# A change to a kernel

A Trainium2 kernel in Tile for eight cores. Each change is traced through the code before it is run; then its result is given, and at the end why.

## The inputs

From the reference program:

~~~python
kernel_name = 'mk_decoder_preln_d1_seqx_r8_5a46d4'
~~~

The reference program's inputs, by name, type and shape, before any split over the cores:

~~~text
x: bfloat16 [32, 128, 128]
ctx_1024: bfloat16 [32, 128, 128]
L0_attn_W_attn: bfloat16 [384, 128]
L0_attn_b_attn: bfloat16 [384]
L0_attn_W_proj: bfloat16 [128, 128]
L0_attn_b_proj: bfloat16 [128]
L0_xattn_Wk: bfloat16 [128, 128]
L0_xattn_Wv: bfloat16 [128, 128]
L0_xattn_bv: bfloat16 [128]
L0_xattn_Wq: bfloat16 [128, 128]
L0_xattn_bq: bfloat16 [128]
L0_xattn_Wo: bfloat16 [128, 128]
L0_xattn_bo: bfloat16 [128]
L0_ffn_router_w: bfloat16 [8, 128]
L0_ffn_w_gate: bfloat16 [8, 128, 256]
L0_ffn_w_up: bfloat16 [8, 128, 256]
L0_ffn_w_down: bfloat16 [8, 256, 128]
L0_ffn_sw_gate: bfloat16 [128, 256]
L0_ffn_sw_up: bfloat16 [128, 256]
L0_ffn_sw_down: bfloat16 [256, 128]
L0_ffn_gate_w: bfloat16 [1, 128]
~~~

## The kernel

This version passes the check below. Parts that the changes do not touch are left out, as marked.

~~~python
import numpy as np
from contextlib import ExitStack
import concourse.bass as bass
import concourse.tile as tile
from concourse import mybir
from concourse.kernels.custom_comms.mesh import tile_mesh_allgather_device
F32 = mybir.dt.float32
I32 = mybir.dt.int32
BF = mybir.dt.bfloat16
FH = mybir.dt.float16
ALU = mybir.AluOpType
ACT = mybir.ActivationFunctionType
AX = mybir.AxisListType
ENG = mybir.EngineType
B, T, C, NH, HD, E, F = 4, 128, 128, 16, 8, 8, 256
G, GB = 2, 2
GT = GB * T
SC1 = float(1.0 / np.sqrt(HD))
SC2 = float(1.0 / np.sqrt(C))
LATE_ROUTER = 7000.0
BEFORE_SILU = 9000.0
RD_LO, RD_HI = 1e-30, 1e28
def input_shard_spec():
    s = (("core_a", "core_b", "hbm"), None, None)
    return {"x": s, "ctx_1024": s}
def _consts():
# ... lines 27 to 31 left out
    frep = np.tile(f.T, (NH, 1)).astype(np.float32)
# ... lines 33 to 44 left out
    def __init__(self, eng, dur, fn, deps, uses):
        self.engs = eng if isinstance(eng, tuple) else (eng,)
        self.durs = dur if isinstance(dur, tuple) else (dur,)
        self.fns = fn if isinstance(fn, tuple) else (fn,)
        self.uses, self.deps = uses, list(dict.fromkeys(d for d in deps if d is not None))
        self.end = self.start = self.prio = None
        self.eng, self.dur, self.fn = self.engs[0], min(self.durs), self.fns[0]
class Psum:
    def __init__(self, pool, tag, shape, dt, name):
        self.args, self.tag, self.pool, self.t, self.users, self.held = (shape, dt, name), tag, pool, None, [], False
        self.last = None
    def __getitem__(self, key):
        if self.t is None:
            shape, dt, name = self.args
            self.t = self.pool.tile(shape, dt, name=name, tag=self.tag)
        return self.t[key]
class Plan:
    HOP = {"PE": 197.0, "ACT": 155.0, "DVE": 165.0, "POOL": 170.0, "DMA": 0.0}
    SAME = {"PE": 3.0, "ACT": 143.0, "DVE": 127.0, "POOL": 130.0, "DMA": 0.0}
    LOOK = 30.0
    SPARE = 1.5
    WARM_AT = 1500.0
    def __init__(self, slots):
        self.ops, self.slots = [], slots
        self.warm_end = self.warm_fn = None
    def op(self, eng, dur, fn, deps=(), uses=(), bias=0.0, after=0.0):
        o = Op(eng, dur, fn, list(deps), list(uses))
        o.bias, o.after, o.idx = bias, after, len(self.ops)
        for u in o.uses:
            u.users.append(o)
        self.ops.append(o)
        return o
# ... lines 77 to 82 left out
        def prio(o):
            if o.prio is None:
                o.prio = o.dur + max([self.HOP[o.eng] * 0.7 + prio(n) for n in succ[o]], default=0.0)
            return o.prio
# ... lines 87 to 156 left out
def kernel(tc: tile.TileContext, ins: dict, outs: list) -> None:
# ... lines 158 to 162 left out
    V, S, PE, GP = nc.vector, nc.scalar, nc.tensor, nc.gpsimd
    with ExitStack() as es:
        P = es.enter_context(tc.tile_pool(name="persist", bufs=1))
        W = es.enter_context(tc.tile_pool(name="work", bufs=2))
        PM = es.enter_context(tc.psum_pool(name="ps_b", bufs=6))
        PA = es.enter_context(tc.psum_pool(name="ps_acc", bufs=1))
        PD = es.enter_context(tc.psum_pool(name="ps_warm", bufs=1))
        def load(eng, shape, dt, src, name):
            t = P.tile(shape, dt, name=name)
            eng.dma_start(out=t[:], in_=src)
            return t
        x_sb = P.tile([128, B, C], BF, name="x_sb")
# ... lines 175 to 179 left out
        ones = P.tile([128, 128], BF, name="ones")
        GP.memset(ones[:], 1.0)
        ih = P.tile([128, 128], FH, name="ih")
        ib = P.tile([128, 128], BF, name="ib")
# ... lines 184 to 190 left out
        wqx = P.tile([128, C + 1], BF, name="wqx")
# ... lines 192 to 199 left out
        rw = P.tile([9, C], BF, name="rw")
        nc.sync.dma_start(out=rw[0:8, :], in_=ins["L0_ffn_router_w"][:])
        nc.sync.dma_start(out=rw[8:9, :], in_=ins["L0_ffn_gate_w"][:])
        wg = P.tile([128, 9, F], BF, name="wg")
        wu = P.tile([128, 9, F], BF, name="wu")
        wd = P.tile([128, 9, 2, C], BF, name="wd")
# ... lines 206 to 208 left out
        nc.sync.dma_start(out=wu[:, 8, :], in_=ins["L0_ffn_sw_up"][:])
        nc.sync.dma_start(out=wd[:, 0:8, :, :], in_=ins["L0_ffn_w_down"][:].rearrange("e (k p) d -> p e k d", p=128))
        nc.sync.dma_start(out=wd[:, 8, :, :], in_=ins["L0_ffn_sw_down"][:].rearrange("(k p) d -> p k d", p=128))
        shf = load(nc.sync, [128, 2 * GB * C], FH, sh_d[:, :], "shf")
        pmat_t = P.tile([128, 2, T // 2], BF, name="pmat_t")
        GP.affine_select(out=pmat_t[:], in_=ones[:].rearrange("k (j p) -> k j p", j=2), pattern=[[-1, 2], [-2, T // 2]],
                         compare_op=ALU.is_equal, fill=0.0, base=0, channel_multiplier=1)
        tri_t = P.tile([128, 2, T // 2], BF, name="tri_t")
# ... lines 217 to 219 left out
        eps = P.tile([128, 1], F32, name="eps")
        V.memset(eps[:], 1e-5)
        vaug = P.tile([128, B, NH, HD + 1], FH, name="vaug")
        V.memset(vaug[:], 1.0)
        v2 = P.tile([128, B, C + 1], BF, name="v2")
# ... lines 225 to 227 left out
        def sb(shape, dt, name):
            return P.tile(shape, dt, name=name)
        def pm_(shape, dt, name):
            return Psum(PM, "b", shape, dt, name)
        PL = Plan({"b": 6, "y": 1, "d": 1})
        lean = [0.0]
        def op1(*a, **k):
            k["bias"] = k.get("bias", 0.0) + lean[0]
            return PL.op(*a, **k)
        op = op1
# ... lines 238 to 244 left out
        def norm(src, srcdep, dst, name, uses=(), eng="DVE", durs=(200, 223), newton=False):
            st, mv, rs = sb([128, 6], F32, "st" + name), sb([128, 2], F32, "mv" + name), sb([128, 1], F32, "rs" + name)
            a = op("DVE", durs[0], lambda: V.bn_stats(out=st[:], in_=src()), [srcdep], uses)
            m = a = op("DVE", 75, lambda: V.bn_aggr(out=mv[:], in_=st[:]), [a])
            if newton:
                ve, t = sb([128, 1], F32, "ve" + name), sb([128, 1], F32, "tn" + name)
                pl = lambda f, a: op("POOL", 148, f, [a], bias=-3000.0)
                a = pl(lambda: GP.tensor_scalar(out=ve[:], in0=mv[:, 1:2], scalar1=1e-5, scalar2=None, op0=ALU.add), a)
                a = pl(lambda: GP.tensor_scalar(out=rs[:].bitcast(I32), in0=ve[:].bitcast(I32), scalar1=-0.5, scalar2=1597463007.0,
                                                op0=ALU.mult, op1=ALU.add), a)
                for _ in range(3):
                    a = pl(lambda: GP.tensor_tensor(out=t[:], in0=rs[:], in1=rs[:], op=ALU.mult), a)
                    a = pl(lambda: GP.tensor_tensor(out=t[:], in0=t[:], in1=ve[:], op=ALU.mult), a)
                    a = pl(lambda: GP.tensor_scalar(out=t[:], in0=t[:], scalar1=-0.5, scalar2=1.5, op0=ALU.mult, op1=ALU.add), a)
                    a = pl(lambda: GP.tensor_tensor(out=rs[:], in0=rs[:], in1=t[:], op=ALU.mult), a)
            else:
                a = op("ACT", 188, lambda: S.activation(out=rs[:], in_=mv[:, 1:2], func=ACT.Ln, bias=eps[:]), [a])
                a = op("ACT", 94, lambda: S.activation(out=rs[:], in_=rs[:], func=ACT.Exp, scale=-0.5), [a])
                exps.append(a)
            E_ = V if eng == "DVE" else GP
            return op(eng, durs[1], lambda: E_.tensor_scalar(out=dst, in0=src(), scalar1=mv[:, 0:1], scalar2=rs[:], op0=ALU.subtract, op1=ALU.mult), [a, m], uses)
        def evac(dst, src, deps, uses, dur=(158, 131), **k):
            return op(("ACT", "DVE"), dur, (lambda: S.copy(out=dst, in_=src()), lambda: V.tensor_copy(out=dst, in_=src())), deps, uses, **k)
        def transp(dst, src, dep, name):
            tp = pm_([128, T], FH, "tp" + name)
            a = op("PE", 70, lambda: PE.transpose(tp[:], src, ih[:]), [dep, did], [tp])
            return evac(dst, lambda: tp[:], [a], [tp])
        exps, lates = [], []
        yb = [Psum(PA, "y", [128, NH, 16], F32, f"y{b}") for b in range(B)]
        wT_ps = pm_([128, 3, C], BF, "wT_ps")
        wT = sb([128, 4, C], BF, "wT")
        a = None
        for i in range(3):
            a = op("PE", 70, lambda i=i: PE.transpose(wT_ps[:, i, :], wat[:, i, :], ib[:]), [dwat, did], [wT_ps])
        owT = evac(wT[:, 0:3, :], lambda: wT_ps[:], [a], [wT_ps], (371, 460))
        qm, kT, xT = [sb([128, 4, T], FH, f"qm{b}") for b in range(B)], [sb([128, T], FH, f"kT{b}") for b in range(B)], [sb([128, T], FH, f"xT{b}") for b in range(B)]
        oq, ok_, ov_ = [None] * B, [None] * B, [None] * B
        def qkv(b):
            xn = sb([128, C], FH, f"xn1_{b}")
            pool = b >= 2
            a = norm(lambda: x_sb[:, b, :], dx[b], xn[:], f"a{b}", eng="POOL" if pool else "DVE", durs=(202, 763 if pool else 223))
            x_ = transp(xT[b][:], xn[:], a, f"a{b}")
            ps = pm_([128, 3, T], F32, f"qkv{b}")
            a = op("PE", 70, lambda: PE.matmul(ps[:, 1], lhsT=wT[:, 1, :], rhs=xT[b][:], start=True, stop=True), [x_, owT], [ps])
            a = op("PE", 70, lambda: PE.matmul(ps[:, 0], lhsT=wT[:, 0, :], rhs=xT[b][:].rearrange("c (p j) -> c j p", j=2), start=True, stop=True), [a], [ps])
            a = op("PE", 70, lambda: PE.matmul(ps[:, 2], lhsT=xT[b][:], rhs=wT[:, 2, :], start=True, stop=True), [a], [ps])
            ok_[b] = op("DVE", 263, lambda: V.scalar_tensor_tensor(out=kT[b][:], in0=ps[:, 1], scalar=batt[:, 1:2], in1=frep, op0=ALU.add, op1=ALU.mult), [a, dcf], [ps])
            oq[b] = op("DVE", 663, lambda: V.scalar_tensor_tensor(out=qm[b][:], in0=ps[:, 0].unsqueeze(1).to_broadcast([128, 4, T]), scalar=batt[:, 0:1], in1=fq,
                                                                  op0=ALU.add, op1=ALU.mult), [a, dcf], [ps])
            ov_[b] = evac(vaug[:, b, :, 0:HD], lambda: ps[:, 2].rearrange("k (h d) -> k h d", h=NH), [a], [ps], (158, 200))
        oav = [None] * B
        def attn(b):
            prev, spss, scores = [], [pm_([128, 4, T], F32, f"s{b}{j}") for j in range(4)], []
            for j0 in range(0, 4, 2):
                def score(j0=j0):
                    for j in (j0, j0 + 1):
                        PE.matmul(spss[j][:], lhsT=kT[b][32 * j:32 * j + 32, :], rhs=qm[b][32 * j:32 * j + 32, :, :], start=True, stop=True)
                scores += [op("PE", 260, score, [oq[b], ok_[b]], spss[j0:j0 + 2])] * 2
            for j in range(4):
                sps = spss[j]
                pt, pm = sb([128, 4, T], BF, f"pt{b}{j}"), sb([128, 4, T], BF, f"pm{b}{j}")
                a = op("ACT", 478, lambda sps=sps, pt=pt: S.activation(out=pt[:], in_=sps[:], func=ACT.Exp, scale=SC1), [scores[j]], [sps])
                exps.append(a)
                a = op(("POOL", "DVE"), (607, 335), (
                    lambda pt=pt, pm=pm: GP.affine_select(
# ... lines 310 to 312 left out
                def av(j=j, pm=pm):
                    for hh in range(4):
                        h = j * 4 + hh
                        PE.matmul(yb[b][:, h, 0:HD + 1], lhsT=pm[:, hh, :], rhs=vaug[:, b, h, :], start=True, stop=True)
                prev.append(op("PE", 110, av, [a, ov_[b]], [yb[b]]))
            oav[b] = prev
        bp4, mb, kpT = sb([1, C], BF, "bp4"), sb([128, 2 * C + 1], BF, "mb"), sb([128, B, T], FH, "kpT")
        ctxT, bk, rwT, bo = sb([128, B + 1, T], BF, "ctxT"), sb([128, B], F32, "bk"), sb([128, 9], BF, "rwT"), sb([128, C], F32, "bo")
        def prep():
            r = {}
# ... lines 323 to 325 left out
            bps = pm_([1, C], F32, "bps")
            a = op("PE", 70, lambda: PE.matmul(bps[:], lhsT=batt[:, 2:3], rhs=wT[:, 3, :], start=True, stop=False), [a], [bps])
            a = op("PE", 70, lambda: PE.matmul(bps[:], lhsT=ones[0:1, 0:1], rhs=bprow[:], start=False, stop=True), [a, drow], [bps])
            r["bp"] = evac(bp4[:], lambda: bps[:], [a], [bps], (158, 198))
            ctp = pm_([128, B + 1, T], BF, "ctp")
            def tps():
                for b in range(B):
                    PE.transpose(ctp[:, b, :], ctx_sb[:, b, :], ib[:])
                PE.transpose(ctp[:, B, :], wox[:], ib[:])
# ... lines 335 to 340 left out
            b2s = pm_([128, C], F32, "b2s")
            a = op("PE", 70, lambda: PE.matmul(b2s[:], lhsT=bvx[:].to_broadcast([128, 128]), rhs=ctxT[:, B, :], start=True, stop=False), [oc], [b2s])
            a = op("PE", 70, lambda: PE.matmul(b2s[:], lhsT=ones[0:1, :], rhs=borow[:], start=False, stop=True), [a, drow], [b2s])
            ob = evac(bo[:], lambda: b2s[:], [a], [b2s], (158, 198))
            kps = pm_([128, B, T], F32, "kps")
# ... lines 346 to 348 left out
            def vm():
                for b in range(B):
                    PE.matmul(v2ps[:, b, :], lhsT=ctxT[:, b, :], rhs=mb[:, C + 1:2 * C + 1], start=True, stop=True)
            a = op("PE", 240, vm, [om], [v2ps])
            r["v"] = op("DVE", 602, lambda: V.tensor_tensor(out=v2[:, :, 0:C], in0=v2ps[:], in1=bo[:].unsqueeze(1).to_broadcast([128, B, C]), op=ALU.add), [a, ob], [v2ps])
            bkps = pm_([128, B + 8], F32, "bkps")
            def bm():
                for b in range(B):
                    PE.matmul(bkps[:, b:b + 1], lhsT=ctxT[:, b, :], rhs=mb[:, C:C + 1], start=True, stop=True)
# ... lines 358 to 362 left out
            return r
        x2 = [sb([128, C], F32, f"x2_{b}") for b in range(B)]
        x2h = [sb([128, C], FH, f"x2h_{b}") for b in range(B)]
        xn3 = [sb([128, C], FH, f"xn3_{b}") for b in range(B)]
        n3T = [sb([128, GB, T], FH, f"n3T_{g}") for g in range(G)]
        D = [sb([128, 9, T], FH, f"D_{b}") for b in range(B)]
        rds = [sb([128, GB, NH + 1], F32, f"rds_{g}") for g in range(G)]
        ch = [{} for _ in range(B)]
        y_, yT_, x1_, xn2_, n2T_, p2_, cw_ = ([sb([128] + sh, dt, f"{n}{b}") for b in range(B)] for n, sh, dt in (
            ("y", [NH, HD], FH), ("yT", [T], FH), ("x1", [C], F32), ("xn2", [C], FH), ("n2T", [T], FH), ("p2", [T], BF), ("cw", [9], FH)))
        mx_, nm_, ez_, dn_, kp_, tl_, gt_ = ([sb([128, w], F32, f"{n}{b}") for b in range(B)] for n, w in (
            ("mx", 8), ("nm", 1), ("ez", 9), ("dn", 2), ("keep", 8), ("tl", 8), ("gt", 1)))
        def chain(b, r):
            g, i, late, c = b // GB, b % GB, b >= GB, ch[b]
            y, yT, x1, xn2, n2T, p2, cw = y_[b], yT_[b], x1_[b], xn2_[b], n2T_[b], p2_[b], cw_[b]
            mx, nm, ez, dn, keep, tl, gt = mx_[b], nm_[b], ez_[b], dn_[b], kp_[b], tl_[b], gt_[b]
            rd = rds[g][:, i, 0:NH]
            a = op("DVE", 165, lambda: V.reciprocal(out=rd, in_=yb[b][:, :, HD]), oav[b], [yb[b]])
            a = op("DVE", 202, lambda: V.tensor_tensor(out=y[:], in0=yb[b][:, :, 0:HD], in1=rd.unsqueeze(2).to_broadcast([128, NH, HD]), op=ALU.mult), [a], [yb[b]])
            x1p = pm_([128, C], F32, f"x1p{b}")
            t = transp(yT[:], y[:].rearrange("q h d -> q (h d)"), a, f"y{b}")
            def res():
                PE.matmul(x1p[:], lhsT=pmat, rhs=x_sb[:, b, :], start=True, stop=False)
                PE.matmul(x1p[:], lhsT=ones[0:1, 0:T], rhs=bp4[:], start=False, stop=False)
            a = op("PE", 125, res, [a, r["bp"]], [x1p])
            a = op("PE", 70, lambda: PE.matmul(x1p[:], lhsT=yT[:], rhs=wT[:, 3, :], start=False, stop=True), [t, a], [x1p])
            n = norm(lambda: x1p[:], a, xn2[:], f"b{b}", [x1p], durs=(198, 319))
            ox1 = evac(x1[:], lambda: x1p[:], [a], [x1p], (158, 198))
            a = transp(n2T[:], xn2[:], n, f"b{b}")
            s2 = pm_([128, T], F32, f"s2_{b}")
            a = op("PE", 70, lambda: PE.matmul(s2[:], lhsT=kpT[:, b, :], rhs=n2T[:], start=True, stop=True), [a, r["k"]], [s2])
            a = op("ACT", 251, lambda: S.activation(out=p2[:], in_=s2[:], func=ACT.Exp, bias=bk[:, b:b + 1], scale=SC2), [a, r["bk"]], [s2])
            exps.append(a)
            o2 = pm_([128, C + 1], F32, f"o2_{b}")
            a = op("PE", 70, lambda: PE.matmul(o2[:], lhsT=p2[:], rhs=v2[:, b, :], start=True, stop=True), [a, r["v"]], [o2])
            rd2 = rds[g][:, i, NH:NH + 1]
            c["rd"] = a = op("DVE", 71, lambda: V.reciprocal(out=rd2, in_=o2[:, C:C + 1]), [a], [o2])
            a = op("DVE", 263, lambda: V.scalar_tensor_tensor(out=x2[b][:], in0=o2[:, 0:C], scalar=rd2, in1=x1[:], op0=ALU.mult, op1=ALU.add), [a, ox1], [o2])
            lean[0] += LATE_ROUTER if late else 0.0
            c["x2h"] = op(("POOL", "ACT"), (230, 170), (lambda: GP.tensor_copy(out=x2h[b][:], in_=x2[b][:]), lambda: S.copy(out=x2h[b][:], in_=x2[b][:])), [a])
            c["xn3"] = a = norm(lambda: x2[b][:], a, xn3[b][:], f"c{b}", durs=(202, 256), newton=b == 3)
            c["n3T"] = a = transp(n3T[g][:, i, :], xn3[b][:], a, f"c{b}")
            lg = pm_([128, 16], F32, f"lg{b}")
            l = op("PE", 20, lambda: PE.matmul(lg[:, 0:9], lhsT=n3T[g][:, i, :], rhs=rwT[:], start=True, stop=True), [a, r["rw"]], [lg])
            m = op("DVE", 73, lambda: V.max(out=mx[:], in_=lg[:, 0:8]), [l], [lg])
            if late:
                a = op("DVE", 70, lambda: V.tensor_scalar(out=nm[:], in0=mx[:, 0:1], scalar1=-0.5, scalar2=None, op0=ALU.mult), [m])
                h = op("ACT", 60, lambda: S.activation(out=gt[:], in_=lg[:, 8:9], func=ACT.Tanh, scale=0.5), [l], [lg])
                a = op("ACT", 151, lambda: S.activation(out=tl[:], in_=lg[:, 0:8], func=ACT.Tanh, scale=0.5, bias=nm[:]), [a], [lg])
                lates.extend([h, a])
                k = op("DVE", 70, lambda: V.tensor_scalar(out=keep[:], in0=tl[:], scalar1=-1.0, scalar2=1.0, op0=ALU.mult, op1=ALU.add), [a])
                k = op("DVE", 75, lambda: V.reciprocal(out=keep[:], in_=keep[:]), [k])
                a = op("DVE", 75, lambda: V.scalar_tensor_tensor(out=ez[:, 0:8], in0=tl[:], scalar=1.0, in1=keep[:], op0=ALU.add, op1=ALU.mult), [k])
                h = op("DVE", 70, lambda: V.tensor_scalar(out=cw[:, 8:9], in0=gt[:], scalar1=0.5, scalar2=0.5, op0=ALU.mult, op1=ALU.add), [h])
            else:
                a = op("DVE", 70, lambda: V.tensor_scalar(out=nm[:], in0=mx[:, 0:1], scalar1=-1.0, scalar2=None, op0=ALU.mult), [m])
                h = op("ACT", 60, lambda: S.activation(out=ez[:, 8:9], in_=lg[:, 8:9], func=ACT.Exp, scale=-1.0), [l], [lg])
                a = op("ACT", 151, lambda: S.activation(out=ez[:, 0:8], in_=lg[:, 0:8], func=ACT.Exp, bias=nm[:]), [a], [lg])
                exps.extend([h, a])
                h = op("DVE", 69, lambda: V.tensor_scalar(out=dn[:, 1:2], in0=ez[:, 8:9], scalar1=1.0, scalar2=None, op0=ALU.add), [h])
                h = op("DVE", 75, lambda: V.reciprocal(out=gt[:], in_=dn[:, 1:2]), [h])
                h = op("DVE", 69, lambda: V.tensor_copy(out=cw[:, 8:9], in_=gt[:]), [h])
            s = op("DVE", 77, lambda: V.tensor_reduce(out=dn[:, 0:1], in_=ez[:, 0:8], axis=AX.X, op=ALU.add), [a])
            k = op("DVE", 138, lambda: V.scalar_tensor_tensor(out=keep[:], in0=lg[:, 0:8], scalar=mx[:, 1:2], in1=ez[:, 0:8], op0=ALU.is_ge, op1=ALU.mult), [a], [lg])
            s = op("DVE", 75, lambda: V.reciprocal(out=dn[:, 0:1], in_=dn[:, 0:1]), [s])
            a = op("DVE", 100, lambda: V.tensor_scalar(out=cw[:, 0:8], in0=keep[:], scalar1=dn[:, 0:1], scalar2=None, op0=ALU.mult), [k, s])
            c["D"] = []
            for lo in range(0, 9, 2):
                hi = min(lo + 2, 9)
                def dv(lo=lo, hi=hi):
                    for e in range(lo, hi):
                        V.tensor_scalar(out=D[b][:, e, :], in0=ih[:], scalar1=cw[:, e:e + 1], scalar2=None, op0=ALU.mult)
                c["D"].append(op(("POOL", "DVE"), (351 if hi - lo == 2 else 220, 163 * (hi - lo)), (lambda lo=lo, hi=hi: GP.affine_select(
                    out=D[b][:, lo:hi, :], in_=cw[:, lo:hi].unsqueeze(2).to_broadcast([128, hi - lo, T]), pattern=[[0, hi - lo], [-1, T]],
                    compare_op=ALU.is_equal, fill=0.0, base=0, channel_multiplier=1), dv), [a, h]))
        def ffn_parts(g, accv, n3, x3, Dv):
            def res():
                for b in range(GB):
                    for j in range(2):
                        PE.matmul(accv[:, j, :], lhsT=shf[:, (2 * b + j) * 128:(2 * b + j + 1) * 128], rhs=x2h[g * GB + b][:],
                                  start=(b == 0 and j == 0), stop=False, skip_group_check=True)
            def gate(e, gp):
                for k in range(2):
                    PE.matmul(gp[:, k, :], lhsT=wg[:, e, k * 128:(k + 1) * 128], rhs=n3T[g][:].rearrange("c b (j p) -> c j b p", j=2), start=True, stop=True)
            def xp(e0, ne, xps):
                for b in range(GB):
                    PE.matmul(xps[:, 0:ne, b, :], lhsT=xn3[g * GB + b][:], rhs=D[g * GB + b][:, e0:e0 + ne, :], start=True, stop=True)
            def upm(e, i, up, xc):
                for k in range(2):
                    PE.matmul(up[:, k, :], lhsT=wu[:, e, k * 128:(k + 1) * 128], rhs=xc[:, i, :].rearrange("c (b j p) -> c j b p", b=GB, j=2), start=True, stop=True)
            def down(e, hT):
                for j in range(2):
                    for k in range(2):
                        PE.matmul(accv[:, j, :], lhsT=hT[:, k, 128 * j:128 * j + 128], rhs=wd[:, e, k, :], start=False, stop=(e == 8 and k == 1), skip_group_check=True)
            return res, gate, xp, upm, down
        acc = [Psum(*((PA, "y"), (PD, "d"))[g], [128, 2, C], F32, f"acc{g}") for g in range(G)]
        sg = [[sb([128, 2, GT], BF, f"sg{g}{e}") for e in range(9)] for g in range(G)]
        hT = [[sb([128, 2, GT], BF, f"hT{g}{e}") for e in range(9)] for g in range(G)]
        xc = [[sb([128, 2, GT], FH, f"xc{g}{p}") for p in range(5)] for g in range(G)]
        osg = [[None] * 9 for _ in range(G)]
        table, down_, first_gate = [], [None] * G, []
        def gates(g, es):
            _, gate, _, _, _ = ffn_parts(g, acc[g], None, None, None)
            deps = [ch[g * GB + b].get("n3T") for b in range(GB)] if op is op1 else []
            for e in es:
                gp = Psum(PM, "b", [128, 2, GT], F32, f"gp{g}{e}")
                a = op("PE", 270, lambda e=e, gp=gp: gate(e, gp), deps + (table if g or e > 1 else []), [gp])
                first_gate.append(a)
                osg[g][e] = op("ACT", 478, lambda e=e, gp=gp: S.activation(out=sg[g][e][:], in_=gp[:], func=ACT.Silu), [a] + table, [gp])
        def experts(g):
            res, _, xp, upm, down = ffn_parts(g, acc[g], None, None, None)
            first = op is op1
            cs = [ch[g * GB + b] for b in range(GB)]
            last = op("PE", 270, res, [c["x2h"] for c in cs] if first else [], [acc[g]])
            for e0 in range(0, 9, 2):
                ne = min(2, 9 - e0)
                xps = pm_([128, 2, GB, T], F32, f"xps{g}{e0}")
                a = op("PE", 270, lambda e0=e0, ne=ne, xps=xps: xp(e0, ne, xps),
                       [c["D"][e0 // 2] for c in cs] + [c["xn3"] for c in cs] if first else [], [xps])
                x_ = evac(xc[g][e0 // 2][:, 0:ne], lambda ne=ne, xps=xps: xps[:, 0:ne].rearrange("p e b t -> p e (b t)"), [a], [xps], (478, 602) if ne == 2 else (291, 335))
                for i in range(ne):
                    e = e0 + i
                    up = pm_([128, 2, GT], F32, f"up{g}{e}")
                    a = op("PE", 270, lambda e=e, i=i, up=up: upm(e, i, up, xc[g][e // 2]), [x_] + (table if g or e else []), [up])
                    a = op("DVE", 602, lambda e=e, up=up: V.tensor_tensor(out=hT[g][e][:], in0=up[:], in1=sg[g][e][:], op=ALU.mult), [a, osg[g][e]], [up])
                    last = op("PE", 270, lambda e=e: down(e, hT[g][e]), [a, last], [acc[g]])
            down_[g] = last
        flm, fle, fli = sb([128, 2], F32, "flm"), sb([128, 8, 2], F32, "fle"), sb([1, 1], I32, "fli")
        def flags():
            n = GB * (NH + 1)
            ok, okb = sb([128, G, n], F32, "ok"), sb([128, G, n], BF, "okb")
            lo = {"bias": -3e4}
            a = op("POOL", 60, lambda: GP.memset(flm[:], 0.0), **lo)
            last = []
            for g in range(G):
                dv = rds[g][:].rearrange("p b n -> p (b n)")
                a = op("DVE", 86, lambda g=g, dv=dv: V.tensor_scalar(out=ok[:, g], in0=dv, scalar1=RD_LO, scalar2=None, op0=ALU.is_ge), [ch[g * GB + b]["rd"] for b in range(GB)], **lo)
                last.append(op("DVE", 104, lambda g=g, dv=dv: V.scalar_tensor_tensor(out=okb[:, g], in0=dv, scalar=RD_HI, in1=ok[:, g], op0=ALU.is_le, op1=ALU.mult), [a], **lo))
            cnt = pm_([128, G * n], F32, "cnt")
            a = op("PE", 60, lambda: PE.matmul(cnt[:], lhsT=ones[:], rhs=okb[:].rearrange("p g n -> p (g n)"), start=True, stop=True), last, [cnt], **lo)
            a = op("DVE", 130, lambda: V.tensor_reduce(out=flm[:, 0:1], in_=cnt[:], axis=AX.X, op=ALU.add), [a], [cnt], **lo)
            return op("POOL", 100, lambda: tile_mesh_allgather_device(tc, fle[:], flm[:], "R p f -> S p R f", replica_groups=[list(range(8))]), [a] + [d for c in ch for d in c["D"] + [c["x2h"]]])
        def flag_read():
            tot = sb([1, 1], F32, "tot")
            V.tensor_reduce(out=tot[:], in_=fle[0:1, :, 0], axis=AX.X, op=ALU.add)
            V.tensor_scalar(out=fli[:], in0=tot[:], scalar1=8.0 * 128 * G * GB * (NH + 1) - 0.5, scalar2=None, op0=ALU.is_lt)
        def exact_group(g):
            for b in range(g * GB, g * GB + GB):
                yx = PM.tile([128, NH, 16], F32, name="yx", tag="b")
                tps = PM.tile([128, T], BF, name="tps", tag="b")
                PE.transpose(tps[:], tri, ib[:])
                neg = W.tile([128, T], F32, name="neg", tag="neg")
                V.tensor_scalar(out=neg[:], in0=tps[:], scalar1=-1.0, scalar2=1e30, op0=ALU.add, op1=ALU.mult)
                for j in range(4):
                    sps = PM.tile([128, 4, T], F32, name="spx", tag="b")
                    for h in range(4):
                        PE.matmul(sps[:, h, :], lhsT=qm[b][32 * j:32 * j + 32, h, :], rhs=kT[b][32 * j:32 * j + 32, :], start=True, stop=True)
                    sm = W.tile([128, 4, T], F32, name="sm", tag="sm", bufs=1)
                    V.tensor_tensor(out=sm[:], in0=sps[:], in1=neg[:].unsqueeze(1).to_broadcast([128, 4, T]), op=ALU.add)
                    mxx = W.tile([128, 4], F32, name="mxx", tag="mxx")
                    V.tensor_reduce(out=mxx[:], in_=sm[:], axis=AX.X, op=ALU.max)
                    V.tensor_tensor(out=sm[:], in0=sm[:], in1=mxx[:].unsqueeze(2).to_broadcast([128, 4, T]), op=ALU.subtract)
                    pt = W.tile([128, 4, T], BF, name="ptx", tag="ptx")
                    S.activation(out=pt[:], in_=sm[:], func=ACT.Exp, scale=SC1)
                    tpx = PM.tile([128, 4, T], BF, name="tpx", tag="b")
                    for hh in range(4):
                        PE.transpose(tpx[:, hh, :], pt[:, hh, :], ib[:])
                    pm = W.tile([128, 4, T], BF, name="pmx", tag="pmx")
                    V.tensor_copy(out=pm[:], in_=tpx[:])
                    for hh in range(4):
                        h = j * 4 + hh
                        PE.matmul(yx[:, h, 0:HD + 1], lhsT=pm[:, hh, :], rhs=vaug[:, b, h, :], start=True, stop=True)
                i = b % GB
                rd = W.tile([128, NH], F32, name="rd", tag="rd")
                V.reciprocal(out=rd[:], in_=yx[:, :, HD])
                V.tensor_tensor(out=y_[b][:], in0=yx[:, :, 0:HD], in1=rd[:].unsqueeze(2).to_broadcast([128, NH, HD]), op=ALU.mult)
                def tr(dst, src):
                    tp = PM.tile([128, T], FH, name="tpe", tag="b")
                    PE.transpose(tp[:], src, ih[:])
                    V.tensor_copy(out=dst, in_=tp[:])
                def nrm(dst, src):
                    st, mv, rs = (W.tile([128, w], F32, name="e" + n, tag="e" + n) for n, w in (("st", 6), ("mv", 2), ("rs", 1)))
                    V.bn_stats(out=st[:], in_=src)
                    V.bn_aggr(out=mv[:], in_=st[:])
                    S.activation(out=rs[:], in_=mv[:, 1:2], func=ACT.Ln, bias=eps[:])
                    S.activation(out=rs[:], in_=rs[:], func=ACT.Exp, scale=-0.5)
                    V.tensor_scalar(out=dst, in0=src, scalar1=mv[:, 0:1], scalar2=rs[:], op0=ALU.subtract, op1=ALU.mult)
                tr(yT_[b][:], y_[b][:].rearrange("q h d -> q (h d)"))
                x1p = PM.tile([128, C], F32, name="x1pe", tag="b")
                PE.matmul(x1p[:], lhsT=pmat, rhs=x_sb[:, b, :], start=True, stop=False)
                PE.matmul(x1p[:], lhsT=ones[0:1, 0:T], rhs=bp4[:], start=False, stop=False)
                PE.matmul(x1p[:], lhsT=yT_[b][:], rhs=wT[:, 3, :], start=False, stop=True)
                nrm(xn2_[b][:], x1p[:])
                S.copy(out=x1_[b][:], in_=x1p[:])
                tr(n2T_[b][:], xn2_[b][:])
                s2 = PM.tile([128, T], F32, name="s2e", tag="b")
                PE.matmul(s2[:], lhsT=n2T_[b][:], rhs=kpT[:, b, :], start=True, stop=False)
                PE.matmul(s2[:], lhsT=mb[:, C:C + 1].to_broadcast([128, T]), rhs=ctxT[:, b, :], start=False, stop=True)
                m2 = W.tile([128, 1], F32, name="m2", tag="m2")
                V.tensor_reduce(out=m2[:], in_=s2[:], axis=AX.X, op=ALU.max)
                V.tensor_scalar(out=m2[:], in0=m2[:], scalar1=-SC2, scalar2=None, op0=ALU.mult)
                pq = W.tile([128, T], BF, name="pq", tag="pq")
                S.activation(out=pq[:], in_=s2[:], func=ACT.Exp, bias=m2[:], scale=SC2)
                pqT = PM.tile([128, T], BF, name="pqT", tag="b")
                PE.transpose(pqT[:], pq[:], ib[:])
                V.tensor_copy(out=p2_[b][:], in_=pqT[:])
                o2 = PM.tile([128, C + 1], F32, name="o2e", tag="b")
                PE.matmul(o2[:], lhsT=p2_[b][:], rhs=v2[:, b, :], start=True, stop=True)
                rd2 = W.tile([128, 1], F32, name="rd2", tag="rd2")
                V.reciprocal(out=rd2[:], in_=o2[:, C:C + 1])
                V.scalar_tensor_tensor(out=x2[b][:], in0=o2[:, 0:C], scalar=rd2[:], in1=x1_[b][:], op0=ALU.mult, op1=ALU.add)
                V.tensor_copy(out=x2h[b][:], in_=x2[b][:])
                nrm(xn3[b][:], x2[b][:])
                tr(n3T[g][:, i, :], xn3[b][:])
                lg = PM.tile([128, 16], F32, name="lge", tag="b")
                mx, nm, ez, dn, keep, cw = mx_[b], nm_[b], ez_[b], dn_[b], kp_[b], cw_[b]
                PE.matmul(lg[:, 0:9], lhsT=n3T[g][:, i, :], rhs=rwT[:], start=True, stop=True)
                V.max(out=mx[:], in_=lg[:, 0:8])
                V.tensor_scalar(out=nm[:], in0=mx[:, 0:1], scalar1=-1.0, scalar2=None, op0=ALU.mult)
                S.activation(out=ez[:, 0:8], in_=lg[:, 0:8], func=ACT.Exp, bias=nm[:])
                S.activation(out=ez[:, 8:9], in_=lg[:, 8:9], func=ACT.Exp, scale=-1.0)
                V.tensor_scalar(out=dn[:, 1:2], in0=ez[:, 8:9], scalar1=1.0, scalar2=None, op0=ALU.add)
                V.tensor_reduce(out=dn[:, 0:1], in_=ez[:, 0:8], axis=AX.X, op=ALU.add)
                V.reciprocal(out=dn[:], in_=dn[:])
                V.scalar_tensor_tensor(out=keep[:], in0=lg[:, 0:8], scalar=mx[:, 1:2], in1=ez[:, 0:8], op0=ALU.is_ge, op1=ALU.mult)
                V.tensor_scalar(out=cw[:, 0:8], in0=keep[:], scalar1=dn[:, 0:1], scalar2=None, op0=ALU.mult)
                V.tensor_copy(out=cw[:, 8:9], in_=dn[:, 1:2])
                for e in range(9):
                    V.tensor_scalar(out=D[b][:, e, :], in0=ih[:], scalar1=cw[:, e:e + 1], scalar2=None, op0=ALU.mult)
            res, gate, xp, upm, down = ffn_parts(g, acc[g], None, None, None)
            res()
            for e in range(9):
                gp = PM.tile([128, 2, GT], F32, name="gpe", tag="b")
                gate(e, gp)
                sge = W.tile([128, 2, GT], BF, name="sge", tag="sge")
                S.activation(out=sge[:], in_=gp[:], func=ACT.Silu)
                xps = PM.tile([128, 2, GB, T], F32, name="xpe", tag="b")
                xp(e, 1, xps)
                xce = W.tile([128, 1, GT], FH, name="xce", tag="xce")
                V.tensor_copy(out=xce[:], in_=xps[:, 0:1].rearrange("p e b t -> p e (b t)"))
                up = PM.tile([128, 2, GT], F32, name="upe", tag="b")
                upm(e, 0, up, xce)
                he = W.tile([128, 2, GT], BF, name="he", tag="he")
                V.tensor_tensor(out=he[:], in0=up[:], in1=sge[:], op=ALU.mult)
                down(e, he)
        mine = [sb([128, 2, C], BF, f"mine{g}") for g in range(G)]
        every = [sb([128, 8, GT], BF, f"every{g}") for g in range(G)]
        def send(g):
            tile_mesh_allgather_device(tc, every[g][:], mine[g][:].rearrange("p j d -> p (j d)"), "R p f -> S p R f", replica_groups=[list(range(8))])
            ov = out[:].rearrange("(r g b) t d -> g r (b t d)", r=8, g=G)[g].rearrange("r (p f) -> p r f", p=128)
            for i, eng in enumerate((nc.sync, nc.sync if g == 0 else nc.scalar)):
                eng.dma_start(out=ov[:, 4 * i:4 * i + 4, :], in_=every[g][:, 4 * i:4 * i + 4, :])
        for b in range(B):
            lean[0] = 600.0 * (B - 1 - b)
            qkv(b)
# ... lines 618 to 623 left out
        lean[0] = 0.0
        table.append(op("ACT", 1283, lambda: S.preload_act_table_set("silu_and_others"), exps))
        for o in lates:
            o.deps.append(table[0])
        early, todo = set(), list(exps)
        while todo:
            o = todo.pop()
            if o not in early:
                early.add(o)
                o.bias += BEFORE_SILU
                todo += o.deps
        lean[0] = 6000.0
        gates(0, range(9))
        experts(0)
        lean[0] = 0.0
        gates(1, range(9))
        experts(1)
        exch = [flags()]
        d = op("DVE", 335, lambda: V.tensor_copy(out=mine[0][:], in_=acc[0][:]), [down_[0]], [acc[0]], bias=1e5)
        exch.append(op("POOL", 100, lambda: send(0), [d, exch[0]]))
        d = [op("DVE", 200, lambda: V.tensor_copy(out=mine[1][:, 0, :], in_=acc[1][:, 0, :]), [down_[1]], [acc[1]]),
             op("ACT", 200, lambda: S.copy(out=mine[1][:, 1, :], in_=acc[1][:, 1, :]), [down_[1]], [acc[1]])]
        exch.append(op("POOL", 100, lambda: send(1), d + [exch[1]]))
        wps_ = PD.tile([128, 128], F32, name="warm", tag="d")
        PL.warm_fn = lambda: PE.matmul(wps_[:], lhsT=ones[:], rhs=ones[:], start=True, stop=True)
        PL.warm_end = first_gate[0]
        seq = PL.order()
        cut = seq.index(exch[0])
        assert all(o.eng != "POOL" or o in exch for o in seq[cut:])
        with tc.manual_schedule(engines={ENG.PE, ENG.Activation, ENG.DVE, ENG.Pool}):
            for o in seq[:cut]:
                if o.fn is not None:
                    o.fn()
        with tc.manual_schedule(engines={ENG.PE, ENG.Activation, ENG.DVE}):
            for o in seq[cut:]:
                if o.fn is not None:
                    o.fn()
        flag_read()
        bad = nc.values_load(fli[:], engines=[ENG.PE, ENG.Activation, ENG.DVE, ENG.Pool, ENG.SP])
        with tc.If(bad > 0, preferred_fallthrough_block=False):
            for g in range(G):
                exact_group(g)
                V.tensor_copy(out=mine[g][:], in_=acc[g][:])
                send(g)
~~~

## The check

Each version is built for the chip and then run in the instruction-level simulator with its race detector on. The run must end, and the outputs must be finite and agree with the reference within bounds. A version can fail by a data race, a semaphore race, a deadlock, NaN or inf, wrong values, a read of memory that it has not written, or a refusal by the build. The simulator fills memory that was never written with NaN and refuses most reads of bytes that still belong to an earlier tile. Tile gives a tile its slot at its first write; tiles of one tag take their slots in the order in which the code first writes them, while other ready work may be reordered; a deadlock over slots is found when the kernel is built.

## Change 1, to the kernel above

~~~diff
--- before.py
+++ after.py
@@ -405,23 +405,14 @@
             lg = pm_([128, 16], F32, f"lg{b}")
             l = op("PE", 20, lambda: PE.matmul(lg[:, 0:9], lhsT=n3T[g][:, i, :], rhs=rwT[:], start=True, stop=True), [a, r["rw"]], [lg])
             m = op("DVE", 73, lambda: V.max(out=mx[:], in_=lg[:, 0:8]), [l], [lg])
-            if late:
-                a = op("DVE", 70, lambda: V.tensor_scalar(out=nm[:], in0=mx[:, 0:1], scalar1=-0.5, scalar2=None, op0=ALU.mult), [m])
-                h = op("ACT", 60, lambda: S.activation(out=gt[:], in_=lg[:, 8:9], func=ACT.Tanh, scale=0.5), [l], [lg])
-                a = op("ACT", 151, lambda: S.activation(out=tl[:], in_=lg[:, 0:8], func=ACT.Tanh, scale=0.5, bias=nm[:]), [a], [lg])
-                lates.extend([h, a])
-                k = op("DVE", 70, lambda: V.tensor_scalar(out=keep[:], in0=tl[:], scalar1=-1.0, scalar2=1.0, op0=ALU.mult, op1=ALU.add), [a])
-                k = op("DVE", 75, lambda: V.reciprocal(out=keep[:], in_=keep[:]), [k])
-                a = op("DVE", 75, lambda: V.scalar_tensor_tensor(out=ez[:, 0:8], in0=tl[:], scalar=1.0, in1=keep[:], op0=ALU.add, op1=ALU.mult), [k])
-                h = op("DVE", 70, lambda: V.tensor_scalar(out=cw[:, 8:9], in0=gt[:], scalar1=0.5, scalar2=0.5, op0=ALU.mult, op1=ALU.add), [h])
-            else:
-                a = op("DVE", 70, lambda: V.tensor_scalar(out=nm[:], in0=mx[:, 0:1], scalar1=-1.0, scalar2=None, op0=ALU.mult), [m])
-                h = op("ACT", 60, lambda: S.activation(out=ez[:, 8:9], in_=lg[:, 8:9], func=ACT.Exp, scale=-1.0), [l], [lg])
-                a = op("ACT", 151, lambda: S.activation(out=ez[:, 0:8], in_=lg[:, 0:8], func=ACT.Exp, bias=nm[:]), [a], [lg])
-                exps.extend([h, a])
-                h = op("DVE", 69, lambda: V.tensor_scalar(out=dn[:, 1:2], in0=ez[:, 8:9], scalar1=1.0, scalar2=None, op0=ALU.add), [h])
-                h = op("DVE", 75, lambda: V.reciprocal(out=gt[:], in_=dn[:, 1:2]), [h])
-                h = op("DVE", 69, lambda: V.tensor_copy(out=cw[:, 8:9], in_=gt[:]), [h])
+            a = op("DVE", 70, lambda: V.tensor_scalar(out=nm[:], in0=mx[:, 0:1], scalar1=-0.5, scalar2=None, op0=ALU.mult), [m])
+            h = op("ACT", 60, lambda: S.activation(out=gt[:], in_=lg[:, 8:9], func=ACT.Tanh, scale=0.5), [l], [lg])
+            a = op("ACT", 151, lambda: S.activation(out=tl[:], in_=lg[:, 0:8], func=ACT.Tanh, scale=0.5, bias=nm[:]), [a], [lg])
+            lates.extend([h, a])
+            k = op("DVE", 70, lambda: V.tensor_scalar(out=keep[:], in0=tl[:], scalar1=-1.0, scalar2=1.0, op0=ALU.mult, op1=ALU.add), [a])
+            k = op("DVE", 75, lambda: V.reciprocal(out=keep[:], in_=keep[:]), [k])
+            a = op("DVE", 75, lambda: V.scalar_tensor_tensor(out=ez[:, 0:8], in0=tl[:], scalar=1.0, in1=keep[:], op0=ALU.add, op1=ALU.mult), [k])
+            h = op("DVE", 70, lambda: V.tensor_scalar(out=cw[:, 8:9], in0=gt[:], scalar1=0.5, scalar2=0.5, op0=ALU.mult, op1=ALU.add), [h])
             s = op("DVE", 77, lambda: V.tensor_reduce(out=dn[:, 0:1], in_=ez[:, 0:8], axis=AX.X, op=ALU.add), [a])
             k = op("DVE", 138, lambda: V.scalar_tensor_tensor(out=keep[:], in0=lg[:, 0:8], scalar=mx[:, 1:2], in1=ez[:, 0:8], op0=ALU.is_ge, op1=ALU.mult), [a], [lg])
             s = op("DVE", 75, lambda: V.reciprocal(out=dn[:, 0:1], in_=dn[:, 0:1]), [s])
@@ -439,8 +430,8 @@
             def res():
                 for b in range(GB):
                     for j in range(2):
-                        PE.matmul(accv[:, j, :], lhsT=shf[:, (2 * b + j) * 128:(2 * b + j + 1) * 128], rhs=x2h[g * GB + b][:],
-                                  start=(b == 0 and j == 0), stop=False, skip_group_check=True)
+                        PE.matmul(accv[j][:, j, :], lhsT=shf[:, (2 * b + j) * 128:(2 * b + j + 1) * 128], rhs=x2h[g * GB + b][:],
+                                  start=(b == 0 and (j == 0 or accv[1] is not accv[0])), stop=False, skip_group_check=True)
             def gate(e, gp):
                 for k in range(2):
                     PE.matmul(gp[:, k, :], lhsT=wg[:, e, k * 128:(k + 1) * 128], rhs=n3T[g][:].rearrange("c b (j p) -> c j b p", j=2), start=True, stop=True)
@@ -450,12 +441,12 @@
             def upm(e, i, up, xc):
                 for k in range(2):
                     PE.matmul(up[:, k, :], lhsT=wu[:, e, k * 128:(k + 1) * 128], rhs=xc[:, i, :].rearrange("c (b j p) -> c j b p", b=GB, j=2), start=True, stop=True)
-            def down(e, hT):
-                for j in range(2):
+            def down(e, hT, js=(0, 1)):
+                for j in js:
                     for k in range(2):
-                        PE.matmul(accv[:, j, :], lhsT=hT[:, k, 128 * j:128 * j + 128], rhs=wd[:, e, k, :], start=False, stop=(e == 8 and k == 1), skip_group_check=True)
+                        PE.matmul(accv[j][:, j, :], lhsT=hT[:, k, 128 * j:128 * j + 128], rhs=wd[:, e, k, :], start=False, stop=(e == 8 and k == 1), skip_group_check=True)
             return res, gate, xp, upm, down
-        acc = [Psum(*((PA, "y"), (PD, "d"))[g], [128, 2, C], F32, f"acc{g}") for g in range(G)]
+        acc = [[Psum(PA, "y", [128, 2, C], F32, "acc0")] * 2, [Psum(PD, "d", [128, 2, C], F32, "acc10"), Psum(PA, "y", [128, 2, C], F32, "acc11")]]
         sg = [[sb([128, 2, GT], BF, f"sg{g}{e}") for e in range(9)] for g in range(G)]
         hT = [[sb([128, 2, GT], BF, f"hT{g}{e}") for e in range(9)] for g in range(G)]
         xc = [[sb([128, 2, GT], FH, f"xc{g}{p}") for p in range(5)] for g in range(G)]
@@ -473,7 +464,7 @@
             res, _, xp, upm, down = ffn_parts(g, acc[g], None, None, None)
             first = op is op1
             cs = [ch[g * GB + b] for b in range(GB)]
-            last = op("PE", 270, res, [c["x2h"] for c in cs] if first else [], [acc[g]])
+            last = op("PE", 270, res, [c["x2h"] for c in cs] if first else [], list(dict.fromkeys(acc[g])))
             for e0 in range(0, 9, 2):
                 ne = min(2, 9 - e0)
                 xps = pm_([128, 2, GB, T], F32, f"xps{g}{e0}")
@@ -485,8 +476,11 @@
                     up = pm_([128, 2, GT], F32, f"up{g}{e}")
                     a = op("PE", 270, lambda e=e, i=i, up=up: upm(e, i, up, xc[g][e // 2]), [x_] + (table if g or e else []), [up])
                     a = op("DVE", 602, lambda e=e, up=up: V.tensor_tensor(out=hT[g][e][:], in0=up[:], in1=sg[g][e][:], op=ALU.mult), [a, osg[g][e]], [up])
-                    last = op("PE", 270, lambda e=e: down(e, hT[g][e]), [a, last], [acc[g]])
-            down_[g] = last
+                    if g and e == 8:
+                        down_[g] = [op("PE", 135, lambda e=e, j=j: down(e, hT[g][e], (j,)), [a, last], [acc[g][j]]) for j in range(2)]
+                    else:
+                        last = op("PE", 270, lambda e=e: down(e, hT[g][e]), [a, last], list(dict.fromkeys(acc[g])))
+                        down_[g] = [last] * 2
         flm, fle, fli = sb([128, 2], F32, "flm"), sb([128, 8, 2], F32, "fle"), sb([1, 1], I32, "fli")
         def flags():
             n = GB * (NH + 1)
@@ -506,6 +500,7 @@
             tot = sb([1, 1], F32, "tot")
             V.tensor_reduce(out=tot[:], in_=fle[0:1, :, 0], axis=AX.X, op=ALU.add)
             V.tensor_scalar(out=fli[:], in0=tot[:], scalar1=8.0 * 128 * G * GB * (NH + 1) - 0.5, scalar2=None, op0=ALU.is_lt)
+        mine = [sb([128, 2, C], BF, f"mine{g}") for g in range(G)]
         def exact_group(g):
             for b in range(g * GB, g * GB + GB):
                 yx = PM.tile([128, NH, 16], F32, name="yx", tag="b")
@@ -589,7 +584,8 @@
                 V.tensor_copy(out=cw[:, 8:9], in_=dn[:, 1:2])
                 for e in range(9):
                     V.tensor_scalar(out=D[b][:, e, :], in0=ih[:], scalar1=cw[:, e:e + 1], scalar2=None, op0=ALU.mult)
-            res, gate, xp, upm, down = ffn_parts(g, acc[g], None, None, None)
+            accx = PM.tile([128, 2, C], F32, name="accx", tag="b")
+            res, gate, xp, upm, down = ffn_parts(g, [accx, accx], None, None, None)
             res()
             for e in range(9):
                 gp = PM.tile([128, 2, GT], F32, name="gpe", tag="b")
@@ -605,7 +601,7 @@
                 he = W.tile([128, 2, GT], BF, name="he", tag="he")
                 V.tensor_tensor(out=he[:], in0=up[:], in1=sge[:], op=ALU.mult)
                 down(e, he)
-        mine = [sb([128, 2, C], BF, f"mine{g}") for g in range(G)]
+            V.tensor_copy(out=mine[g][:], in_=accx[:])
         every = [sb([128, 8, GT], BF, f"every{g}") for g in range(G)]
         def send(g):
             tile_mesh_allgather_device(tc, every[g][:], mine[g][:].rearrange("p j d -> p (j d)"), "R p f -> S p R f", replica_groups=[list(range(8))])
@@ -639,10 +635,10 @@
         gates(1, range(9))
         experts(1)
         exch = [flags()]
-        d = op("DVE", 335, lambda: V.tensor_copy(out=mine[0][:], in_=acc[0][:]), [down_[0]], [acc[0]], bias=1e5)
+        d = op("DVE", 335, lambda: V.tensor_copy(out=mine[0][:], in_=acc[0][0][:]), down_[0], [acc[0][0]], bias=1e5)
         exch.append(op("POOL", 100, lambda: send(0), [d, exch[0]]))
-        d = [op("DVE", 200, lambda: V.tensor_copy(out=mine[1][:, 0, :], in_=acc[1][:, 0, :]), [down_[1]], [acc[1]]),
-             op("ACT", 200, lambda: S.copy(out=mine[1][:, 1, :], in_=acc[1][:, 1, :]), [down_[1]], [acc[1]])]
+        d = [op("ACT", 158, lambda: S.copy(out=mine[1][:, 0, :], in_=acc[1][0][:, 0, :]), [down_[1][0]], [acc[1][0]]),
+             op("DVE", 200, lambda: V.tensor_copy(out=mine[1][:, 1, :], in_=acc[1][1][:, 1, :]), [down_[1][1]], [acc[1][1]])]
         exch.append(op("POOL", 100, lambda: send(1), d + [exch[1]]))
         wps_ = PD.tile([128, 128], F32, name="warm", tag="d")
         PL.warm_fn = lambda: PE.matmul(wps_[:], lhsT=ones[:], rhs=ones[:], start=True, stop=True)
@@ -663,5 +659,4 @@
         with tc.If(bad > 0, preferred_fallthrough_block=False):
             for g in range(G):
                 exact_group(g)
-                V.tensor_copy(out=mine[g][:], in_=acc[g][:])
                 send(g)
~~~

### Trace

1. Hunks, in order.
 - chain: the Exp router arm is deleted, and every b takes the Tanh arm. It touches `nm, gt, tl, keep, ez, dn, cw` of b=0,1, the `lg0/lg1` banks, `exps` and `lates`.
 - `res`: indexes `accv[j][:, j, :]` with a new start rule.
 - `down`: gains `js` and indexes `accv[j]`.
 - `acc`: group 0 is one Psum listed twice (tag y). Group 1 is acc10 (tag d) and acc11 (tag y).
 - `experts`: uses are deduplicated. The last down of group 1 is split per j, and `down_` becomes a list.
 - `mine` moves above `exact_group`.
 - `exact_group`: accumulates in `accx` (pool PM, tag b) and copies it to `mine[g]` itself.
 - Evacuations: new operands, and ACT and DVE swap halves. The copy in the If loop is removed.

2. Is the Tanh arm arithmetically right for b=0,1? With `nm = -0.5*mx`, `tl = tanh((lg-mx)/2)`. Then `keep = 1-tl`, its reciprocal, and `ez = (tl+1)/(1-tl) = exp(lg-mx)`. At the maximum tl=0 and ez=1, and z≤0 keeps 1-tl between 1 and 2, so no zero is divided. The gate is 0.5+0.5*tanh(lg/2), the sigmoid that the old arm formed as 1/(1+exp(-lg)). Values agree up to table error. The later `tensor_reduce` reads `ez[:, 0:8]`, which is written.

3. Does a deleted write leave a reader? `ez[:, 8:9]` and `dn[:, 1:2]` are no longer written by the main chain for b<2. Main readers use `ez[:, 0:8]` and `dn[:, 0:1]`. `exact_group` writes both columns before `V.reciprocal(out=dn[:], in_=dn[:])`. `tl` and `gt` exist for all four b in `mx_, nm_, ez_, ... gt_`. Both columns close.

4. Is there a dependency cycle through the table? `lates` now has eight ops, each given `table[0]` by `o.deps.append(table[0])`. The table depends on `exps`: norm Exps, attention Exps and p2 Exps. None of those depends on `cw`, `D` or a router result of another b. The router's output goes to D, then xp, up and down, none of which is in `exps`. The graph stays acyclic. The Trainium skill warns (ScalarE page) that a function missing from the active set gives wrong values; Tanh under `silu_and_others` is what the b=2,3 arm of the passing kernel runs, and the skill says the compiler back end puts a load before every activation that needs one.

5. Can tag b (6 slots) fill before the table load? lg0, lg1 and lg2 can wait for Tanh, and gp00 and gp01 (`table if g or e > 1 else []`) can wait for Silu. That is 5 held. Chain 3 needs x1p3 and a transpose tile at once, which is 2, and an attention score op takes two. Before the change lg0 and lg1 drained through Exp, so this pressure is new. Whether it happens is decided by `order`, whose body is left out. The printed lines raise all ancestors of `exps` by BEFORE_SILU=9000, against 6000 for `gates(0, ...)`, and Psum has a `held` field. The lg matmuls of b=0,1 are not `exps` ancestors once the arm is gone, so they rank below. This step stays a possible stall, not a shown one.

6. acc0: `[Psum]*2` is one object, so `accv[1] is not accv[0]` is False and start holds only for b=0, j=0. That clears the bank's bits; j=1 of b=0 then finds clear bits and overwrites, and b=1 adds. The PSUM page states this idiom for disjoint columns. acc1: two objects, so start holds at b=0 for j=0 in acc10 and j=1 in acc11, each clearing its own bank. Downs e=0..8 use start=False and add. Both sums are correct.

7. Who reads the unused halves? acc10 columns j=1 and acc11 columns j=0 are never written. The evacuations read `acc[1][0][:, 0, :]` and `acc[1][1][:, 1, :]` only. Nothing unwritten is read. Both engines may read PSUM and write bf16 into SBUF.

8. Tag y has one slot: yb0..yb3, acc0, acc11. acc0's last user is now the `mine[0]` copy, carrying bias 1e5 and depending on `down_[0]`. acc11's first write is `res` of group 1. Can the copy need group 1? Its only dep is `down_[0]`, whose chain uses D, sg, xc and hT of group 0 and, through `table`, the Exps of b=2,3, but no write of acc11. Can group 1's up tiles block it? Each up is drained by the DVE multiply into persistent hT, which needs no acc, and each gp by Silu. If acc11 took the slot before acc0, group 1 could finish and the evacuation would free it too. No cycle follows in either order. An op with two Psum uses already exists (`spss[j0:j0+2]`), though on one tag; how `order` counts two tags is left out.

9. Would the old exact branch have needed acc0 after acc11 took its slot? It would, but `res` and `down` there now receive `[accx, accx]`, and the If copy is deleted. No access to acc0 remains past the `mine[0]` copy, so release is not delayed and no stale read arises.

10. accx: first written by `res()`, held over 27 tiles of tag b (gp, xps, up, nine times) until the `mine[g]` copy. Would the sixth later tile demand its slot? yx in the same pool is held while sps and tpx of j=1..3, six tiles, are first written; with strict rotation the sixth would block on it. Tile allocates from free slots, so five remain for three tiles a trip. Start is b=0, j=0 only, as in step 6. `mine` is bound before `exact_group` is called, and bytes are written before `send(g)`.

11. Split down: e==8 of g=1 gives two ops, each with deps `[a, last]` and its own accumulator; `j=j` is bound. `down_[1][0]` feeds ACT on acc10, while PE may still write acc11 and DVE reads acc11 only after `down_[1][1]`. Different banks, so the collision rule of the PSUM page is not met. `down_[0]` is `[last]*2`, deduplicated in Op.

12. Banks: 6+1+1 = 8, unchanged; acc10 follows `warm` on tag d just as acc1 did. The assert on Pool ops after the cut: exch[0] still depends on all D and x2h, so Pool ops of all four chains precede it.

13. Weighing: no certain fault was found. The riskiest new access is acc11 in the single y slot, closed by the early `mine[0]` copy and by exact_group's move to accx. The remaining risk is the tag b pressure of step 5, which would show in the build. The forecast is a pass.

Verdict before the run: it passes the check (chance of passing: 77 in 100).

### Result

The version passed the check.

## Why change 1 passed

A near version deadlocked:

~~~text
concourse.bass_interp.DeadlockException: Deadlock detected!
Tile acc11_1230 (needed by I-1231, InstMatmult from kernel.py::433) is waiting for a slot of tag 'y' of pool 'ps_acc' (bufs=1); all of that tag's slots are held by acc0_881.
If the tiles on a line above must be live at the same time, raise bufs= for their tag or give some of them another tag.
Core 0, ins I-1232, InstMatmult from kernel.py::433 deadlocked waiting for instruction I-1231, InstMatmult from kernel.py::433 to start in instruction I-1232
Core 0, ins I-1233, InstMatmult from kernel.py::433 deadlocked waiting for instruction I-1231, InstMatmult from kernel.py::433 to start in instruction I-1233
[cut]
~~~

From that version to this one:

~~~diff
--- before.py
+++ after.py
@@ -432,5 +432,5 @@
                     for j in range(2):
                         PE.matmul(accv[j][:, j, :], lhsT=shf[:, (2 * b + j) * 128:(2 * b + j + 1) * 128], rhs=x2h[g * GB + b][:],
-                                  start=(b == 0 and j == 0), stop=False, skip_group_check=True)
+                                  start=(b == 0 and (j == 0 or accv[1] is not accv[0])), stop=False, skip_group_check=True)
             def gate(e, gp):
                 for k in range(2):
@@ -501,4 +501,5 @@
             V.tensor_reduce(out=tot[:], in_=fle[0:1, :, 0], axis=AX.X, op=ALU.add)
             V.tensor_scalar(out=fli[:], in0=tot[:], scalar1=8.0 * 128 * G * GB * (NH + 1) - 0.5, scalar2=None, op0=ALU.is_lt)
+        mine = [sb([128, 2, C], BF, f"mine{g}") for g in range(G)]
         def exact_group(g):
             for b in range(g * GB, g * GB + GB):
@@ -584,5 +585,6 @@
                 for e in range(9):
                     V.tensor_scalar(out=D[b][:, e, :], in0=ih[:], scalar1=cw[:, e:e + 1], scalar2=None, op0=ALU.mult)
-            res, gate, xp, upm, down = ffn_parts(g, acc[g], None, None, None)
+            accx = PM.tile([128, 2, C], F32, name="accx", tag="b")
+            res, gate, xp, upm, down = ffn_parts(g, [accx, accx], None, None, None)
             res()
             for e in range(9):
@@ -600,5 +602,5 @@
                 V.tensor_tensor(out=he[:], in0=up[:], in1=sge[:], op=ALU.mult)
                 down(e, he)
-        mine = [sb([128, 2, C], BF, f"mine{g}") for g in range(G)]
+            V.tensor_copy(out=mine[g][:], in_=accx[:])
         every = [sb([128, 8, GT], BF, f"every{g}") for g in range(G)]
         def send(g):
@@ -658,5 +660,3 @@
             for g in range(G):
                 exact_group(g)
-                for j in range(2):
-                    V.tensor_copy(out=mine[g][:, j, :], in_=acc[g][j][:, j, :])
                 send(g)
~~~

The place most easily broken is the single slot of pool `ps_acc`, tag `y`: `acc0` holds it for group 0 and `acc11` needs it for group 1. Tile frees a slot only after every accessor of its tile. In this version the last reader of `acc0` is the `mine[0]` copy from `acc[0][0][:]`, which depends only on `down_[0]`, so the slot comes free in the main schedule.

The near version shows what `ffn_parts(g, [accx, accx], ...)` prevents. There `exact_group(0)` ran `res` and `down` on `acc[g]`, and the If loop then copied `acc[g][j]`. Those accesses to `acc0` stand after the whole main schedule, so its release did too, while `acc11` had to be written inside that schedule. The message says the same: `acc11_1230`, needed by I-1231, waits for tag 'y', "all of that tag's slots are held by acc0_881". Its source line is the matmul of `res`.

Now the exact branch accumulates in `accx`, a tag `b` tile, and copies it to `mine[g]` itself. The rule comes from the message and from Tile's release after all accessors. Before change 1, `acc0` was also read in the If; it was protected because group 1 used only tag `d`, so nothing in the main schedule wanted the slot again.

On a chip. No chip run of this version is shown, and a pass in the simulator leaves that open.

The trace in hindsight. Step 9 decided it: it asks whether the exact branch still needs `acc0` after `acc11` takes the slot, and closes that with `accx` and the deleted If copy. The near run confirms it.

One claim in step 5 is false: "Chain 3 needs x1p3 and a transpose tile at once". The last `x1p` matmul depends on `t`, the finished evacuation of that transpose, so `res` may first write `x1p` after the transpose tile is free; nothing printed forces both. The count of 5 held tiles stands.

Step 5 rested on `order`, which is left out. The pass settles that its tag `b` pressure does not deadlock in this build, and that `accx` finds a slot. Whether the run entered the If arm is not printed, so its values stay open.

To carry over. When a change gives a second accumulator the tag of an earlier one with bufs=1, look for any access to the earlier tile that stands later in the code, a fallback If branch included, because the slot is not freed before it.
